# A change to a kernel

A Trainium2 kernel in raw Bass. Each change is traced through the code before it is run; then its result is given, and at the end why.

## The inputs

From the reference program:

~~~python
kernel_name = 'mk_adaln_ffn_d1_seqx_r4_d3d012'
_drawn_inputs = setup_inputs
def setup_inputs(seed: int=0):
    np.random.seed(seed)
    _w = jnp.asarray
    def _rec_inputs():
        import jax
        import jax.numpy as jnp
        _rk = jax.random.key(seed)
        x = -1.394e-06 + 0.9999 * jax.random.normal(jax.random.fold_in(_rk, 1), (4, 512, 512), jnp.float32)
        _lenS = 512 - jax.random.randint(jax.random.fold_in(_rk, 7), (4,), 0, max(1, 512 // 4) + 1, jnp.int32)
        _lenS2 = 512 - jax.random.randint(jax.random.fold_in(_rk, 8), (4,), 0, max(1, 512 // 4) + 1, jnp.int32)
        cond_2048 = -0.00499425 + 1.0058 * jax.random.normal(jax.random.fold_in(_rk, 11), (4, 512), jnp.float32)
        return (x, cond_2048)
    x, cond_2048 = _rec_inputs()
    def _L0_cond_setup():
        import jax, jax.numpy as jnp
        import numpy as np
        B, T, D = (16, 128, 512)
        key = jax.random.key(seed)
        k0, k1, k2, k3 = jax.random.split(key, 4)
        scale = 1.0 / np.sqrt(D)
        return {'initial_state': jax.random.normal(k0, (B, D), jnp.float32), 'inputs': jax.random.normal(k1, (B, T, D), jnp.float32), 'W_ih': jax.random.normal(k2, (D, 3 * D), jnp.float32) * scale, 'W_hh': jax.random.normal(k3, (D, 3 * D), jnp.float32) * scale, 'b_ih': jnp.zeros((3 * D,), jnp.float32), 'b_hh': jnp.zeros((3 * D,), jnp.float32)}
    _L0_cond_all = _L0_cond_setup()
    _L0_cond_in = {k: v for k, v in _L0_cond_all.items() if k in ('W_ih', 'W_hh', 'b_ih', 'b_hh')}
    del _L0_cond_all
    def _L0_ffn_setup():
        import jax, jax.numpy as jnp
        import numpy as np
        B, T, D, E, H = (4, 512, 512, 4, 2048)
        TOPK = 2
        CAPACITY_FACTOR = 1
        key = jax.random.key(seed)
        k0, k1, k2, k3 = jax.random.split(key, 4)
        x = jax.random.normal(k0, (B, T, D), dtype=jnp.float32)
        Wg = jax.random.normal(k1, (D, E), dtype=jnp.float32) * 0.02
        bg = jnp.zeros((E,), dtype=jnp.float32)
        W1 = jax.random.normal(k2, (E, D, H), dtype=jnp.float32) * (1.0 / np.sqrt(D))
        W2 = jax.random.normal(k3, (E, H, D), dtype=jnp.float32) * (1.0 / np.sqrt(H))
        return {'x': x, 'Wg': Wg, 'bg': bg, 'W1': W1, 'W2': W2}
    _L0_ffn_all = _L0_ffn_setup()
    _L0_ffn_in = {k: v for k, v in _L0_ffn_all.items() if k in ('Wg', 'bg', 'W1', 'W2')}
    del _L0_ffn_all
    return {'x': x, 'cond_2048': cond_2048, 'L0_cond_W_ih': _L0_cond_in['W_ih'], 'L0_cond_W_hh': _L0_cond_in['W_hh'], 'L0_cond_b_ih': _L0_cond_in['b_ih'], 'L0_cond_b_hh': _L0_cond_in['b_hh'], 'L0_ffn_Wg': _L0_ffn_in['Wg'], 'L0_ffn_bg': _L0_ffn_in['bg'], 'L0_ffn_W1': _L0_ffn_in['W1'], 'L0_ffn_W2': _L0_ffn_in['W2']}
def setup_inputs(seed=0):
    import zlib
    import numpy as np
    out = dict(_drawn_inputs(seed))
    spreads = {'L0_cond_b_ih': (0.0, 0.1), 'L0_cond_b_hh': (0.0, 0.1), 'L0_ffn_bg': (0.0, 0.1)}
    factors = {'cond_2048': 3.948}
    for name, (base, spread) in spreads.items():
        noise = np.random.default_rng([zlib.crc32(name.encode()), seed]).standard_normal(out[name].shape)
        drawn = base * np.exp(spread * noise) if base else spread * noise
        out[name] = jnp.asarray(drawn.astype(out[name].dtype))
    for name, factor in factors.items():
        out[name] = (out[name] * factor).astype(out[name].dtype)
    return out
~~~

## The kernel

This version passes the check below. Parts that the changes do not touch are left out, as marked.

~~~python
from contextlib import ExitStack
import numpy as np
import concourse.bass as bass
from concourse import mybir
ALU = mybir.AluOpType
ACT = mybir.ActivationFunctionType
AX = mybir.AxisListType
RMAX = bass.bass_isa.ReduceOp.max
F32 = mybir.dt.float32
F16 = mybir.dt.float16
BF16 = mybir.dt.bfloat16
I32 = mybir.dt.int32
P = 128
SEG = 16
BURN = 8
ROUGH = 20
FILLED = 24
TOL = float(2.0 ** -20)
SCALE_TO = 10
HIDDEN_TO = float(2.0 ** -16)
WHH, STATE, W1, W2, WIH, X0, BIAS, X1 = range(8)
SEARCH_BITS = 3
SEARCH_PASSES = 10
def gru_moe(nc, x, x_t, cond_t, w_ih, w_hh, b_ih, b_hh, wg, bg, w1, w2, hs_rows, out):
    NB, T, D = x.shape
    N = NB * T
    E, _, H = w1.shape
    CAP = N // E
    L = T // SEG
    COLS = NB * SEG
    KD = D // P
    KH = H // P
    NT = N // P
    NG = CAP // P
    ROW = D + E
    GCOLS = 512
    NC_ = N // GCOLS
    STEPS_C = GCOLS // COLS
    NCAND = 2 ** SEARCH_BITS
    GI_RING = 3
    assert 2 * COLS == P and KD == 4 and NC_ == 4 and STEPS_C == BURN == 8 and NG == 4 and E == 4
    with ExitStack() as ctx:
        def sb(name, shape, dt=F32):
            return ctx.enter_context(nc.sbuf_tensor(name, shape, dt))
        def sem(name):
            return ctx.enter_context(nc.semaphore(name))
        ps = ctx.enter_context(nc.psum_tensor("ps", [P, 8, 512], F32))
# ... lines 48 to 52 left out
        CHUNK_GI = 3 * KD * GCOLS
        gi_rz = big[:, :].bitcast(F16).rearrange("p (n j q) -> p n j q", n=NC_, j=KD)[:, :, :, 0:4 * GCOLS].rearrange(
            "p n j (i g c) -> p n j i g c", i=2, g=2)
        WM = KD * H
# ... lines 57 to 62 left out
        def take(n):
            later[0] += n
            return big[:, later[0] - n:later[0]]
# ... lines 66 to 72 left out
        CHUNKS, CHUNK = 4, WM // 4
# ... lines 74 to 82 left out
        HID_RING = 4
# ... lines 84 to 86 left out
        gone = [KD * 3 * D]
        def gru_tmp(n):
            gone[0] += n
            return wa[:, gone[0] - n:gone[0]]
        rz = gru_tmp(2 * KD * COLS).rearrange("p (j g c) -> p j g c", j=KD, g=2)
        rn = gru_tmp(KD * COLS).rearrange("p (j c) -> p j c", j=KD)
        cand_in = gru_tmp(KD * COLS).rearrange("p (j c) -> p j c", j=KD)
        cand = gru_tmp(KD * COLS).rearrange("p (j c) -> p j c", j=KD)
        zh = gru_tmp(KD * COLS).rearrange("p (j c) -> p j c", j=KD)
        zh_s = zh[:, :, :].rearrange("p j (b s) -> p j b s", s=SEG)
        assert gone[0] <= KD * H
        ocand = sb("ocand", [P, KD, COLS])
        ocand_s = ocand[:, :, :].rearrange("p j (b s) -> p j b s", s=SEG)
        halves = sb("halves", [P, 2, KD, 2, COLS], F16)
        halves_s = halves[:, :, :, :, :].rearrange("p d k i (b s) -> p d k i b s", s=SEG)
        diag = sb("diag", [P, 2, P], BF16)
        carried = sb("carried", [P, 2, KD, COLS])
        gap = wb[:, 0:KD * COLS]
        gap_s = gap.rearrange("p (k b s) -> p k b s", k=KD, s=SEG)
# ... lines 106 to 109 left out
        before = sb("before", [P, P], BF16)
# ... lines 111 to 120 left out
        scale = sb("scale", [P, 8])
# ... lines 122 to 136 left out
        neg_scale = sb("neg_scale", [P, 1])
# ... lines 138 to 155 left out
        slot_no = sb("slot_no", [P, CAP], F16)
        tok_id = sb("tok_id", [P, NT], F16)
        idx = sb("idx", [P, NG], I32)
        idx_out = sb("idx_out", [P, NG], I32)
        p_out = sb("p_out", [P, NG])
        turn = sb("turn", [P, KD, P + E])
        turn_ps = ps[:, :, 0:2 * (P + E)].rearrange("p (n b) (k c) -> p n b k c", b=2, k=2)
        gate_ps = ps[:, 0:4, 0:3 * COLS].rearrange("p j (g c) -> p j g c", g=3)
        names = """small_loaded out_init consts_pool consts_dve bias_ready
             gi_mm gi_high gi_low gi_kept diag_ready sig_done gates_known gi_known x_known wih_high wih_split whh_high x_high x_split peak_ready peak_known chain whh_ready zh_done warmed high_ready state_done low_ready last_low_ready gates_mm rn_done
            candin_ready tanh_done ocand_done start_saved check_a worst_ready worst_mm flag_ready
            gru_over turned probs_in rows_copied rows_stored steps_made exp_in exp_done
            above_ready turn_ready shares_added chunk_peaks total_mm masks_ready eq_mm sel_ready pos_mm pos_ready slots_ready list_mm idx_ready
            gathered tok_turned tokT_ready ffn1_mm hid_ready ffn2_mm y_ready scattered latched w_peak w_peak_all w_scaled w_high w_low prep hid_made hid_high y_scaled tok_high
            tables sp_waited pool_waited dve_waited pe_waited act_waited pool_consts""".split()
        S = {name: sem(name) for name in names}
        S["stage_loaded"] = [sem(f"stage_loaded_{c}") for c in range(4)]
        S["wih_loaded"] = [sem(f"wih_loaded_{g}") for g in range(3)]
        S["whh_loaded"] = [sem(f"whh_loaded_{k}") for k in range(KD)]
# ... lines 175 to 177 left out
        wih_src = w_ih.rearrange("(k p) m -> p k m", p=P)
        w_src = {W1: w1.rearrange("e (c p) h -> e p c h", p=P),
                 W2: w2.rearrange("e (c k p) d -> e p c k d", p=P, c=CHUNKS)}
        rows_dst = hs_rows.rearrange("(c n v) d -> v c n d", v=2, c=COLS)
        ROWS_B = 4
        HIGH, LOW = 0, 1
        W2_SPLIT_AT = (4, 6, 8, 10)
        PRODUCTS = ((HIGH, HIGH), (HIGH, LOW), (LOW, HIGH))
        INJECT = 2
        ORDER = ((INJECT, 0, 0), (INJECT, 1, 0), (HIGH, 1, 0), (INJECT, 2, 0), (HIGH, 0, 0), (HIGH, 2, 0),
                 (INJECT, 3, 0), (HIGH, 0, 1), (HIGH, 1, 1), (LOW, 1, 0), (HIGH, 2, 1), (LOW, 2, 0),
                 (LOW, 0, 0), (HIGH, 2, 2), (HIGH, 1, 2), (HIGH, 0, 2), (LOW, 1, 1), (LOW, 0, 1),
                 (HIGH, 0, 3), (LOW, 0, 2), (LOW, 0, 3), (LOW, 2, 2), (LOW, 1, 2), (HIGH, 1, 3),
                 (LOW, 1, 3), (LOW, 2, 3), (LOW, 2, 1), (HIGH, 2, 3), (HIGH, 3, 0), (LOW, 3, 0),
                 (HIGH, 3, 2), (HIGH, 3, 3), (HIGH, 3, 1), (LOW, 3, 2), (LOW, 3, 3), (LOW, 3, 1))
        FILLS = (13, 2, 2, 1)
        FILL_STEP = sum(FILLS)
        GI_MMS = 12 * KD * 3
        assert FILL_STEP * STEPS_C == GI_MMS
        CHUNK_ORDER = (3, 0, 1, 2)
        WHH_PIECES = 3 * KD
        WHH_AT = {5: (0, 1), 6: (2, 3), 7: (4, 5), 8: (6, 7), 13: (8, 9), 14: (10,), 15: (11,)}
        GI_TO = float(2.0 ** -16)
        BIAS_TO = float(2.0 ** -8)
        LOW_BY = "PPDD"
        POOL_LOWS = LOW_BY.count("P")
        TILES = tuple((CHUNK_ORDER[0], m) for m in range(12)) + tuple(
            (c, 4 * g + j) for c in CHUNK_ORDER[1:] for j in range(KD) for g in range(3))
        def rz_count(t):
            return sum(m < 8 for _, m in TILES[:t])
        def split_by(i):
            return 12 + 3 * (i + (i % STEPS_C == STEPS_C - 1)) // 2
        def x_scale(q):
            return scale[:, X1:X1 + 1] if q else scale[:, X0:X0 + 1]
        def made(i):
            return KD * i
        def lows(i):
            return KD * (i - ROUGH)
        MADE_ROUND, STEPS_ROUND = KD * (L + 1), KD * L
        FIRST = BURN + L
        MADE_F, LOWS_F, STEPS_F = made(FIRST), lows(FIRST), KD * FIRST
# ... lines 219 to 260 left out
        def _(pe):
            def bank_free(t):
                if t >= 4:
                    pe.wait_ge(S["gi_kept"], t - 3)
            pe.wait_ge(S["x_loaded"][0], 16)
            for m in range(12):
# ... lines 267 to 269 left out
                for k in range(KD):
                    mm = pe.matmul(ps[:, 4 + m % 4, :], wih_sb[:, k, m * P:(m + 1) * P], x_first[:, k, :],
                                   start=(k == 0), stop=(k == KD - 1))
                mm.then_inc(S["gi_mm"], 1)
            def fill(first, last):
                for n in range(first, last):
# ... lines 276 to 280 left out
                    if left == 0:
                        if n % GI_MMS == 0:
                            pe.wait_ge(S["wih_split"], KD)
                            pe.wait_ge(S["x_split"], KD * (q + 1))
                        bank_free(tile)
                    mm = pe.matmul(ps[:, 4 + tile % 4, :], wih_parts[:, w, k, m * P:(m + 1) * P],
# ... lines 287 to 289 left out
            def unit(h, j, k, src, products, stop):
                for w in products:
                    for g in range(3):
                        mm = pe.matmul(gate_ps[:, j, g, :], whh_parts[:, k, w, (4 * g + j) * P:(4 * g + j + 1) * P],
                                       halves[:, src, k, h, :], start=False,
                                       stop=(stop and w == products[-1]), skip_group_check=True)
                if stop:
                    mm.then_inc(S["gates_mm"], 1)
            def inject(j, c, cols, parts, steps):
                pe.wait_ge(S["rn_done"], steps + j + 1)
                for part in parts:
                    pe.matmul(gate_ps[:, j, 0:2, :], diag[:, 1 if c in (1, 2) else 0, :], gi_rz[:, c, j, part, :, cols],
                              start=(part == HIGH), stop=False, skip_group_check=True)
            def place(i):
                return (i // STEPS_C + CHUNK_ORDER[0]) % NC_, slice(i % STEPS_C * COLS, (i % STEPS_C + 1) * COLS)
            def gates_rough(src, i):
                n = FILL_STEP * i
                for k in range(KD):
                    fill(n + sum(FILLS[:k]), n + sum(FILLS[:k + 1]))
                    if k == 0 and i % STEPS_C == 0:
                        pe.wait_ge(S["gi_high"], 8 * (i // STEPS_C) + 8)
                    pe.wait_ge(S["high_ready"], made(i) + k + 1)
                    for j in range(KD):
                        if k == 0:
                            inject(j, *place(i), (HIGH,), KD * i)
                        unit(HIGH, j, k, src, (HIGH,), k == KD - 1)
# ... lines 316 to 346 left out
            def run(base, low_base, steps):
                for c in range(NC_):
                    with pe.Fori(0, STEPS_C // 2) as i:
                        for u in range(2):
                            done = KD * STEPS_C * c + 4 * u
                            gates(u, c, bass.ds(2 * COLS * i + u * COLS, COLS), base + 8 * i + done,
                                  low_base + 8 * i + done, steps + 8 * i + done)
            def any_apart(count):
                pe.wait_ge(S["worst_ready"], count)
                pe.matmul(ps[0:1, 4, 0:1], worst[:, 2:3], ones[:, 0:1], start=True, stop=True).then_inc(S["worst_mm"], 1)
# ... lines 357 to 369 left out
            def states_of(n, k):
                return hs[:, k, 2 * n + 1:2 * n + 3, :].rearrange("p l c -> p (l c)")
# ... lines 372 to 403 left out
            def token_list(e):
                for n in range(NT):
                    pe.wait_ge(S["slots_ready"], NT * e + n + 1)
                    for g in range(NG):
                        mm = pe.matmul(ps[:, 6, g:g + 1], slots[:, n, g * P:(g + 1) * P], tok_id[:, n:n + 1],
                                       start=(n == 0 and g == 0), stop=(n == NT - 1), skip_group_check=True)
                mm.then_inc(S["list_mm"], 1)
            def turn_tokens(e):
                pe.wait_ge(S["gathered"], 16 * NG * e + 16 * NG)
                for g in range(NG):
                    for k in range(KD):
                        mm = pe.transpose(ps[:, 4 + g, k * P:(k + 1) * P], tokrow[:, g, k * P:(k + 1) * P],
                                          ident[:, :])
                    mm.then_inc(S["tok_turned"], 1)
# ... lines 418 to 449 left out
        def _(act):
# ... lines 451 to 458 left out
            act.wait_ge(S["bias_ready"], 1)
            def wih_high(k):
                act.activation(wih_parts[:, HIGH, k, :], wih_sb[:, k, :], ACT.Copy,
                               scale=scale[:, WIH:WIH + 1]).then_inc(S["wih_high"], 1)
            def whh_high(k):
                act.activation(whh_parts[:, k, HIGH, :], whh_sb[:, k, :], ACT.Copy,
                               scale=scale[:, WHH:WHH + 1]).then_inc(S["whh_high"], 1)
            def x_high(q, k):
                if q > 0 and k == 0:
                    act.wait_ge(S["x_split"], KD * q)
                act.activation(x_parts[:, q, HIGH, k, :], xT[:, q + 1, k, :], ACT.Copy,
                               scale=x_scale(q)).then_inc(S["x_high"], 1)
            def keep_tile(t, q, sc, g_sc):
                c, m = TILES[t]
                act.wait_ge(S["gi_mm"], t + 1)
                if m < 8:
                    if rz_count(t) >= GI_RING:
                        act.wait_ge(S["gi_low"], rz_count(t) - GI_RING + 1)
                    act.activation(gi_full[:, rz_count(t) % GI_RING, :], ps[:, 4 + t % 4, :], ACT.Identity,
                                   bias=bias_gi[:, q, m:m + 1], scale=sc).then_inc(S["gi_kept"], 1)
                else:
                    act.activation(gi[:, c, m % 4, 2, :], ps[:, 4 + t % 4, :], ACT.Identity, bias=bsum_g[:, m:m + 1],
                                   scale=g_sc).then_inc(S["gi_kept"], 1)
            def first_tile(m):
                keep_tile(m, 0, gi_scale[:, 0:1], gates_scale[:, 0:1])
                if m < 8:
                    act.wait_ge(S["gi_kept"], m + 1)
                    rz_high(m)
            def rz_high(t):
                c, m = TILES[t]
                act.activation(gi_rz[:, c, m % 4, HIGH, m // 4, :], gi_full[:, rz_count(t) % GI_RING, :], ACT.Copy
                               ).then_inc(S["gi_high"], 1)
            def tile(t):
                q = 1 if TILES[t][0] in (1, 2) else 0
                keep_tile(t, q, GI_TO, un_gi[:, q:q + 1])
            act.wait_ge(S["x_known"], 1)
            for m in range(4):
                first_tile(m)
# ... lines 497 to 504 left out
            first_tile(6)
            act.wait_ge(S["gates_known"], 1)
            whh_high(0)
            first_tile(7)
            whh_high(1)
            whh_high(2)
            first_tile(8)
            whh_high(3)
            for m in range(9, 12):
                first_tile(m)
            def step(base):
                def sig(j):
                    act.wait_ge(S["gates_mm"], base + j + 1)
                    act.activation(rz[:, j, :, :], gate_ps[:, j, 0:2, :], ACT.Sigmoid,
                                   scale=un_gates[:, 0:1]).then_inc(S["sig_done"], 1)
                def tanh(j):
                    act.wait_ge(S["candin_ready"], base + j + 1)
                    act.activation(cand[:, j, :], cand_in[:, j, :], ACT.Tanh,
                                   scale=un_gates[:, 0:1]).then_inc(S["tanh_done"], 1)
                for f, j in ((sig, 0), (sig, 1), (sig, 2), (tanh, 0), (tanh, 1), (sig, 3), (tanh, 2), (tanh, 3)):
                    f(j)
            act.wait_ge(S["gi_known"], 1)
            for i in range(FIRST + L):
                step(KD * i)
                if i == 2 * STEPS_C:
                    act.wait_ge(S["whh_ready"], WHH_PIECES)
                if i >= FILLED:
                    continue
                for t in range(12 + 3 * i // 2, 12 + 3 * (i + 1) // 2):
# ... lines 534 to 536 left out
            def run(steps, n):
                with act.Fori(0, n // 2) as i:
                    for u in range(2):
                        step(steps + 8 * i + 4 * u)
# ... lines 541 to 557 left out
            def w_high(which, c, order):
                if c == 0:
                    act.wait_ge(S["w_scaled"], order + 1)
                act.activation(w_parts[which][:, HIGH, c * CHUNK:(c + 1) * CHUNK], stage[:, c * CHUNK:(c + 1) * CHUNK],
                               ACT.Copy, scale=scale[:, which:which + 1]).then_inc(S["w_high"], 1)
            def tokens_high(e):
                for g in range(NG):
                    act.wait_ge(S["tok_turned"], NG * e + g + 1)
                    act.copy(tokT[:, HIGH, :, g * P:(g + 1) * P],
                             ps[:, 4 + g, :].rearrange("p (k c) -> p k c", k=KD)).then_inc(S["tok_high"], 1)
            def hidden(e):
                for m in range(KH):
                    act.wait_ge(S["ffn1_mm"], KH * e + m + 1)
                    if m >= HID_RING:
                        act.wait_ge(S["hid_ready"], KH * e + m - HID_RING + 1)
                    act.activation(hid_full[:, m % HID_RING, :], ps[:, m % 2, :], ACT.Gelu,
                                   scale=un_hid_in[:, 0:1]).then_inc(S["hid_made"], 1)
                    act.wait_ge(S["hid_made"], KH * e + m + 1)
                    act.activation(hid[:, HIGH, m, :], hid_full[:, m % HID_RING, :], ACT.Copy,
                                   scale=hid_scale[:, 0:1]).then_inc(S["hid_high"], 1)
                    if m in W2_SPLIT_AT:
                        w_high(W2, W2_SPLIT_AT.index(m), 2 * e + 1)
# ... lines 580 to 589 left out
        def _(pool):
# ... lines 591 to 597 left out
            pool.affine_select(out=columns, in_=columns, compare_op=ALU.is_ge, fill=1.0, base=-COLS,
                               pattern=[[0, 2], [-1, COLS]], channel_multiplier=1).then_inc(S["pool_consts"], 1)
            pool.wait_ge(S["pool_consts"], 3)
            pool.memset(before[0:COLS, :], 0.0).then_inc(S["pool_consts"], 1)
            pool.wait_ge(S["pool_consts"], 4)
            pool.affine_select(out=columns[0:COLS], in_=columns[0:COLS], compare_op=ALU.is_ge, fill=1.0, base=0,
                               pattern=[[0, 2], [-1, COLS]], channel_multiplier=1).then_inc(S["consts_pool"], 1)
            pool.wait_ge(S["consts_pool"], 2)
            pool.iota(slot_no[:, :], [[1, CAP]], base=0, channel_multiplier=0,
# ... lines 607 to 625 left out
            pool.tensor_tensor(warm[:, :], ones[:, 0:1], ones[:, 0:1], ALU.mult).then_inc(S["warmed"], 1)
            def step(before, after, dst, base, low):
                def carry(j):
                    pool.wait_ge(S["sig_done"], base + (j + 1))
                    if not isinstance(base, int):
                        pool.sem_inc(S["pool_waited"], 1)
                    pool.tensor_tensor(zh[:, j, :], rz[:, j, 1, :], before(j), ALU.mult).then_inc(S["zh_done"], 1)
                def low_part(j):
                    pool.wait_ge(S["state_done"], base + (j + 1 - KD * (ROUGH - 1)))
                    if not isinstance(base, int):
                        pool.sem_inc(S["pool_waited"], 1)
                    pool.tensor_tensor(halves[:, dst, j, LOW, :], after(j), halves[:, dst, j, HIGH, :], ALU.subtract
                                       ).then_inc(S["low_ready"], 1 + (KD - POOL_LOWS if j == POOL_LOWS - 1 else 0))
# ... lines 639 to 643 left out
            def held(i):
                if i < ROUGH:
                    return lambda j: halves[:, i % 2, j, HIGH, :]
                if i < FIRST:
                    return lambda j: carried[:, i % 2, j, :]
                return lambda j: hs[:, j, i - FIRST, :]
            def kept(l):
                return lambda j: hs[:, j, bass.ds(l, 1), :].rearrange("p o c -> p (o c)")
            for i in range(FIRST + L):
                step(held(i), held(i + 1), 1 - i % 2, KD * i, i >= ROUGH - 1)
            def run(steps):
                with pool.Fori(0, L // 2) as i:
                    for u in range(2):
                        step(kept(2 * i + u), kept(2 * i + (u + 1)), 1 - u, steps + 8 * i + 4 * u, True)
# ... lines 658 to 667 left out
            def gather(e):
                pool.wait_ge(S["idx_ready"], e + 1)
                pool.sem_inc(S["pool_waited"], 1)
                for g in range(NG):
                    pool.indirect_dma_start(
                        out=tokrow[:, g, :], out_offset=None, in_=hs_rows,
                        in_offset=bass.IndirectOffsetOnAxis(ap=idx[:, g:g + 1], axis=0)).then_inc(S["gathered"], 16)
            def scatter(e, g):
                pool.wait_ge(S["y_ready"], NG * e + g + 1)
                pool.sem_inc(S["pool_waited"], 1)
                pool.indirect_dma_start(
                    out=out.rearrange("b t d -> (b t) d"),
                    out_offset=bass.IndirectOffsetOnAxis(ap=idx_out[:, g:g + 1], axis=0),
                    in_=y[:, g, :], in_offset=None, compute_op=ALU.add).then_inc(S["scattered"], 16)
            def peak_of(which, order):
                pool.wait_ge(S["w_peak"], order + 1)
                pool.sem_inc(S["pool_waited"], 1)
                pool.partition_all_reduce(peak_all[:, which:which + 1], peak[:, which:which + 1], P, RMAX
                                          ).then_inc(S["w_peak_all"], 1)
# ... lines 687 to 704 left out
        def _(dve):
# ... lines 706 to 711 left out
            dve.sem_inc(S["rn_done"], KD)
# ... lines 713 to 724 left out
            def link(ins):
                link_n[0] += 1
                ins.then_inc(S["chain"], 1)
                dve.wait_ge(S["chain"], link_n[0])
            def pow2(cols):
                link(dve.tensor_scalar(peak_all[:, cols], peak_all[:, cols], 1e-30, None, ALU.max))
                link(dve.tensor_scalar(unscale[:, cols].bitcast(I32), peak_all[:, cols].bitcast(I32), 0x7F800000, None,
                                       ALU.bitwise_and))
                dve.tensor_scalar(scale[:, cols].bitcast(I32), unscale[:, cols].bitcast(I32), -1.0,
                                  float((254 + SCALE_TO) << 23), ALU.mult, ALU.add)
                link(dve.tensor_scalar(unscale[:, cols].bitcast(I32), unscale[:, cols].bitcast(I32),
                                       -float(SCALE_TO << 23), None, ALU.add))
# ... lines 737 to 752 left out
            dve.sem_inc(S["peak_ready"], 1)
# ... lines 754 to 761 left out
            def gi_scales(q):
                link(dve.scalar_tensor_tensor(gi_scale[:, q:q + 1], scale[:, WIH:WIH + 1], GI_TO,
                                              scale[:, X0 if q == 0 else X1:(X0 if q == 0 else X1) + 1],
                                              ALU.mult, ALU.mult))
                link(dve.tensor_scalar(bias_gi[:, q, :], bsum[:, 0:8], gi_scale[:, q:q + 1], None, ALU.mult))
            gi_scales(0)
            dve.sem_inc(S["x_known"], 1)
            def rz_high(t):
                c, m = TILES[t]
                dve.wait_ge(S["gi_kept"], t + 1)
                dve.tensor_copy(gi_rz[:, c, m % 4, HIGH, m // 4, :], gi_full[:, rz_count(t) % GI_RING, :]
                                ).then_inc(S["gi_high"], 1)
            def rz_low(t):
                c, m = TILES[t]
                dve.wait_ge(S["gi_high"], rz_count(t + 1))
                dve.tensor_tensor(gi_rz[:, c, m % 4, LOW, m // 4, :], gi_full[:, rz_count(t) % GI_RING, :],
                                  gi_rz[:, c, m % 4, HIGH, m // 4, :], ALU.subtract).then_inc(S["gi_low"], 1)
            for m in range(4):
                rz_low(m)
            def wih_low(k):
                dve.wait_ge(S["wih_high"], k + 1)
                dve.scalar_tensor_tensor(wih_parts[:, LOW, k, :], wih_sb[:, k, :], scale[:, WIH:WIH + 1],
                                         wih_parts[:, HIGH, k, :], ALU.mult, ALU.subtract).then_inc(S["wih_split"], 1)
            def x_low(qk):
                q, k = qk
                dve.wait_ge(S["x_high"], KD * q + k + 1)
                dve.scalar_tensor_tensor(x_parts[:, q, LOW, k, :], xT[:, q + 1, k, :],
                                         x_scale(q),
                                         x_parts[:, q, HIGH, k, :], ALU.mult, ALU.subtract).then_inc(S["x_split"], 1)
            for k in range(KD):
                dve.wait_ge(S["whh_loaded"][k], 16)
# ... lines 793 to 800 left out
            dve.sem_inc(S["peak_ready"], 1)
            wih_low(KD - 1)
            rz_low(6)
            dve.wait_ge(S["peak_known"], 2)
            pow2(slice(WHH, STATE + 1))
            dve.tensor_tensor(un_gates[:, :], unscale[:, WHH:WHH + 1], unscale[:, STATE:STATE + 1], ALU.mult)
# ... lines 807 to 810 left out
            dve.sem_inc(S["gates_known"], 1)
# ... lines 812 to 818 left out
            dve.sem_inc(S["peak_ready"], 1)
            dve.wait_ge(S["peak_known"], 3)
            link(dve.tensor_tensor(peak_all[:, X1:X1 + 1], peak_all[:, X1:X1 + 1], bias_room[:, :], ALU.max))
            pow2(slice(X1, X1 + 1))
# ... lines 823 to 829 left out
            dve.sem_inc(S["diag_ready"], 1)
            dve.sem_inc(S["gi_known"], 1)
            def whh_low(n):
                k, g = divmod(n, 3)
                cols = slice(g * D, (g + 1) * D)
                dve.wait_ge(S["whh_high"], k + 1)
                dve.scalar_tensor_tensor(whh_parts[:, k, LOW, cols], whh_sb[:, k, cols], scale[:, WHH:WHH + 1],
                                         whh_parts[:, k, HIGH, cols], ALU.mult, ALU.subtract).then_inc(S["whh_ready"], 1)
            def step(gi_n, after, src, base, low, moved=False, between=()):
                dst = 1 - src
# ... lines 840 to 843 left out
                else:
                    old = lambda a, j: a[:, j, :]
                    ocand_, zh_ = ocand, zh
                    high_of = lambda j: halves[:, dst, j, HIGH, :]
                def reset(j):
                    dve.wait_ge(S["sig_done"], base + j + 1)
                    dve.scalar_tensor_tensor(rn[:, j, :], gate_ps[:, j, 2, :], bhn_s[:, j:j + 1], rz[:, j, 0, :],
                                             ALU.add, ALU.mult).then_inc(S["rn_done"], 1)
                def candidate_in(j):
                    dve.wait_ge(S["rn_done"], base + (KD + j + 1))
                    dve.tensor_tensor(cand_in[:, j, :], rn[:, j, :], gi_n(j), ALU.add).then_inc(S["candin_ready"], 1)
                def one_less_z(j):
                    dve.wait_ge(S["tanh_done"], base + j + 1)
                    dve.scalar_tensor_tensor(ocand[:, j, :], rz[:, j, 1, :], -1.0, cand[:, j, :],
                                             ALU.add, ALU.mult).then_inc(S["ocand_done"], 1)
                def blend(j):
                    dve.wait_ge(S["zh_done"], base + j + 1)
                    dve.wait_ge(S["ocand_done"], base + j + 1)
                    dve.scalar_tensor_tensor(high_of(j), old(ocand_, j), neg_scale[:, 0:1], old(zh_, j),
                                             ALU.mult, ALU.add).then_inc(S["high_ready"], 1)
                def keep_state(j):
                    dve.scalar_tensor_tensor(after(j), old(ocand_, j), neg_scale[:, 0:1], old(zh_, j),
                                             ALU.mult, ALU.add).then_inc(S["state_done"], 1)
                def first_column(after_too):
                    if after_too:
                        link(dve.tensor_scalar(hs_s[:, :, 0, :, 0:1], h0[:, :, :].unsqueeze(3),
                                               scale[:, STATE:STATE + 1], None, ALU.mult))
                    link(dve.tensor_scalar(halves_s[:, dst, :, HIGH, :, 0:1], h0[:, :, :].unsqueeze(3),
                                           scale[:, STATE:STATE + 1], None, ALU.mult))
                def other_work(j):
                    for f, n in between:
                        f(n)
                def low_part(j):
                    dve.wait_ge(S["state_done"], base + (j + 1 - KD * (ROUGH - 1)))
                    whole = hs[:, j, 0, :] if moved else after(j)
                    dve.tensor_tensor(halves[:, dst, j, LOW, :], whole, halves[:, dst, j, HIGH, :], ALU.subtract
                                      ).then_inc(S["last_low_ready"], 1 + (POOL_LOWS if j == KD - 1 else 0))
                exact = ((reset, 0), (candidate_in, 0), (reset, 1), (candidate_in, 1), (reset, 2),
                         (one_less_z, 0), (candidate_in, 2), (blend, 0), (keep_state, 0), (one_less_z, 1),
                         (reset, 3), (blend, 1), (candidate_in, 3), (one_less_z, 2), (keep_state, 1), (blend, 2),
                         (one_less_z, 3), (keep_state, 2), (blend, 3), (keep_state, 3), (low_part, 2),
                         (low_part, 3))
                rough = ((reset, 0), (candidate_in, 0), (reset, 1), (candidate_in, 1), (one_less_z, 0), (reset, 2),
                         (blend, 0), (candidate_in, 2), (one_less_z, 1), (reset, 3), (blend, 1), (candidate_in, 3),
                         (one_less_z, 2), (blend, 2), (one_less_z, 3), (blend, 3), (other_work, 0))
                for n, (f, j) in enumerate(exact if low else rough):
                    f(j)
                    if moved and n == 0:
                        first_column(low)
                if low:
                    other_work(0)
            def shift(count, ends, starts, starts_all):
                for k in range(KD):
                    ins = dve.tensor_copy(starts(k), ends(k))
                ins.then_inc(S["start_saved"], 1)
                dve.wait_ge(S["start_saved"], 3 * count + 1)
                dve.tensor_copy(halves[:, 0, :, HIGH, :], starts_all).then_inc(S["start_saved"], 1)
                dve.wait_ge(S["start_saved"], 3 * count + 2)
                dve.sem_inc(S["high_ready"], KD)
                dve.tensor_tensor(halves[:, 0, :, LOW, :], starts_all, halves[:, 0, :, HIGH, :],
                                  ALU.subtract).then_inc(S["start_saved"], 1)
                dve.wait_ge(S["start_saved"], 3 * count + 3)
                dve.sem_inc(S["low_ready"], KD)
                dve.sem_inc(S["last_low_ready"], KD)
            def next_start(count):
                shift(count, lambda k: hs_s[:, k, L, :, 0:SEG - 1], lambda k: hs_s[:, k, 0, :, 1:SEG],
                      hs[:, :, 0, :])
            for i in range(FIRST + L):
# ... lines 912 to 914 left out
                if s == 0 and i <= FILLED:
                    dve.wait_ge(S["gi_kept"], 12 * (q + 1))
                if moved and i == FIRST - 1:
                    after = lambda j: hs_s[:, j, 0, :, 1:SEG]
# ... lines 919 to 932 left out
            def run(steps):
                with dve.Fori(0, NC_) as c:
                    with dve.Fori(0, STEPS_C // 2) as i:
                        for u in range(2):
                            slot = STEPS_C * c + 2 * i + (u + 1)
                            step(lambda j, u=u: gi[:, bass.ds(c, 1), j, 2, bass.ds(2 * COLS * i + u * COLS, COLS)
                                                   ].rearrange("p o c -> p (o c)"),
                                 lambda j, slot=slot: hs[:, j, bass.ds(slot, 1), :].rearrange(
                                     "p k o c -> p (k o) c" if isinstance(j, slice) else "p o c -> p (o c)"),
                                 u, steps + KD * STEPS_C * c + 8 * i + 4 * u, True)
            def check(count):
                dve.wait_ge(S["low_ready"], count * MADE_ROUND + (LOWS_F + MADE_ROUND))
                dve.wait_ge(S["state_done"], count * STEPS_ROUND + (STEPS_F + STEPS_ROUND - KD * (ROUGH - 1)))
                for k in range(KD):
                    dve.tensor_tensor(gap_s[:, k, :, 0:SEG - 1], hs_s[:, k, L, :, 0:SEG - 1], hs_s[:, k, 0, :, 1:SEG],
                                      ALU.subtract)
                dve.tensor_reduce(worst[:, 1:2], hs[:, :, L, :], AX.XY, ALU.max, apply_absolute_value=True
                                  ).then_inc(S["check_a"], 2)
                dve.wait_ge(S["check_a"], 4 * count + 2)
                dve.tensor_reduce(worst[:, 0:1], gap_s[:, :, :, 0:SEG - 1], AX.XYZ, ALU.max, apply_absolute_value=True
                                  ).then_inc(S["check_a"], 1)
                dve.wait_ge(S["check_a"], 4 * count + 3)
                dve.scalar_tensor_tensor(worst[:, 2:3], worst[:, 1:2], TOL, worst[:, 0:1],
                                         ALU.mult, ALU.is_lt).then_inc(S["worst_ready"], 1)
                next_start(count)
                dve.wait_ge(S["worst_mm"], count + 1)
                dve.tensor_copy(flag[0:1, bass.ds(count, 1)], ps[0:1, 4, 0:1]).then_inc(S["check_a"], 1)
                dve.wait_ge(S["check_a"], 4 * count + 4)
                dve.sem_inc(S["dve_waited"], 1)
            check(0)
# ... lines 963 to 972 left out
            PREPS = 4
            def find_peak(which, order):
                for c in range(CHUNKS):
                    chunk_max(which, c, order)
                whole_max(which, order)
            def chunk_max(which, c, order):
                dve.wait_ge(S["stage_loaded"][c], 16 * order + 16)
                dve.tensor_reduce(chunk_peak[:, c:c + 1], stage[:, c * CHUNK:(c + 1) * CHUNK], AX.X, ALU.max,
                                  apply_absolute_value=True).then_inc(S["chunk_peaks"], 1)
            def whole_max(which, order):
                dve.wait_ge(S["chunk_peaks"], CHUNKS * order + CHUNKS)
                dve.tensor_reduce(peak[:, which:which + 1], chunk_peak[:, :], AX.X, ALU.max).then_inc(S["w_peak"], 1)
            def set_scale(which, order):
# ... lines 986 to 994 left out
                dve.tensor_scalar(unscale[:, col].bitcast(I32), unscale[:, col].bitcast(I32),
                                  -float(SCALE_TO << 23), None, ALU.add).then_inc(S["prep"], 1)
                dve.wait_ge(S["prep"], PREPS * order + 3)
            def w1_scales(order):
                dve.tensor_tensor(un_hid_in[:, :], unscale[:, W1:W1 + 1], unscale[:, STATE:STATE + 1], ALU.mult)
                dve.scalar_tensor_tensor(hid_scale[:, :], scale[:, W1:W1 + 1], HIDDEN_TO, scale[:, STATE:STATE + 1],
                                         ALU.mult, ALU.mult).then_inc(S["prep"], 1)
                dve.wait_ge(S["prep"], PREPS * order + 4)
                dve.sem_inc(S["w_scaled"], 1)
            def w2_scales(order):
                dve.scalar_tensor_tensor(un_y[:, :], un_hid_in[:, :], 1.0 / HIDDEN_TO, unscale[:, W2:W2 + 1],
                                         ALU.mult, ALU.mult).then_inc(S["prep"], 1)
                dve.wait_ge(S["prep"], PREPS * order + 4)
                dve.sem_inc(S["w_scaled"], 1)
            def w_low(which, c, order):
                dve.wait_ge(S["w_high"], CHUNKS * order + c + 1)
                cols = slice(c * CHUNK, (c + 1) * CHUNK)
                dve.scalar_tensor_tensor(w_parts[which][:, LOW, cols], stage[:, cols], scale[:, which:which + 1],
                                         w_parts[which][:, HIGH, cols], ALU.mult, ALU.subtract).then_inc(S["w_low"], 2)
# ... lines 1014 to 1021 left out
            for n in range(NT):
                dve.wait_ge(S["turned"], n + 1)
                dve.tensor_reduce(lg[:, n, :], turn_ps[:, n % 4, :, :, P:P + E].rearrange("p b k e -> p e b k"), AX.XY,
                                  ALU.add).then_inc(S["shares_added"], 1)
                if n % 4 == 3 and n < NT - 1:
                    chunk_max(W1, n // 4, 0)
# ... lines 1028 to 1071 left out
                dve.tensor_reduce(thr[:, :], keep[:, :, :], AX.X, ALU.max).then_inc(S["chain"], 1)
# ... lines 1073 to 1091 left out
            def one_hot(e, blocks):
                for n in blocks:
                    dve.tensor_scalar(slots[:, n, :], slot_no[:, :], pos[:, bass.ds(e, 1), n:n + 1].rearrange("p o n -> p (o n)"),
                                      None, ALU.is_equal).then_inc(S["slots_ready"], 1)
            def make_idx(e):
                dve.wait_ge(S["list_mm"], e + 1)
                dve.tensor_copy(idx[:, :], ps[:, 6, 0:NG]).then_inc(S["idx_ready"], 1)
            def tokens_low(e):
                for g in range(NG):
                    dve.wait_ge(S["tok_high"], NG * e + g + 1)
                    dve.tensor_tensor(tokT[:, LOW, :, g * P:(g + 1) * P],
                                      ps[:, 4 + g, :].rearrange("p (k c) -> p k c", k=KD),
                                      tokT[:, HIGH, :, g * P:(g + 1) * P], ALU.subtract).then_inc(S["tokT_ready"], 1)
            def latch(e):
                dve.tensor_copy(idx_out[:, :], idx[:, :])
                dve.tensor_copy(p_out[:, :], tokrow[:, :, bass.ds(D + e, 1)].rearrange("p g o -> p (g o)")
                                ).then_inc(S["latched"], 1)
                dve.wait_ge(S["latched"], e + 1)
            def hidden_low(e, m):
                dve.wait_ge(S["hid_high"], KH * e + m + 1)
                dve.scalar_tensor_tensor(hid[:, LOW, m, :], hid_full[:, m % HID_RING, :], hid_scale[:, 0:1],
                                         hid[:, HIGH, m, :], ALU.mult, ALU.subtract).then_inc(S["hid_ready"], 1)
            def weigh(e, g):
                dve.wait_ge(S["ffn2_mm"], NG * e + g + 1)
                dve.tensor_scalar(y[:, g, :], ps[:, 2 + g % 2, :], un_y[:, 0:1], p_out[:, g:g + 1],
                                  ALU.mult, ALU.mult).then_inc(S["y_ready"], 1)
            def first_product(e, last):
                for m in range(KH):
                    hidden_low(e, m)
                    if m < 4 and not last:
                        one_hot(e + 1, range(4 * m, 4 * m + 4))
                    if m in W2_SPLIT_AT:
                        w_low(W2, W2_SPLIT_AT.index(m), 2 * e + 1)
                    if m == 12 and not last:
                        make_idx(e + 1)
# ... lines 1127 to 1173 left out
def kernel(**inputs):
# ... lines 1175 to 1178 left out
    for name, a in laid_out(inputs).items():
        a = np.ascontiguousarray(a)
        arrays[f"in_{name}"] = a
        args.append(nc.dram_tensor(f"in_{name}", a.shape, mybir.dt.from_np(a.dtype), kind="ExternalInput").ap())
    shape = inputs['x'].shape
    experts = inputs['L0_ffn_Wg'].shape[1]
    hs_rows = nc.dram_tensor("hs_rows", (shape[0] * shape[1], shape[2] + experts), F32, kind="Internal").ap()
    out = nc.dram_tensor("out_0", shape, F32, kind="ExternalOutput").ap()
# ... lines 1187 to 1190 left out
~~~

## The check

Each version is built for the chip and then run in the instruction-level simulator with its race detector on. The run must end, and the outputs must be finite and agree with the reference within bounds. A version can fail by a data race, a semaphore race, a deadlock, NaN or inf, wrong values, a read of memory that it has not written, or a refusal by the build. The simulator fills memory that was never written with NaN and refuses most reads of bytes that still belong to an earlier tile.

## Change 1, to the kernel above

~~~diff
--- before.py
+++ after.py
@@ -93,6 +93,7 @@
         cand_in = gru_tmp(KD * COLS).rearrange("p (j c) -> p j c", j=KD)
         cand = gru_tmp(KD * COLS).rearrange("p (j c) -> p j c", j=KD)
         zh = gru_tmp(KD * COLS).rearrange("p (j c) -> p j c", j=KD)
+        wz = sb("wz", [P, KD, COLS])
         zh_s = zh[:, :, :].rearrange("p j (b s) -> p j b s", s=SEG)
         assert gone[0] <= KD * H
         ocand = sb("ocand", [P, KD, COLS])
@@ -162,7 +163,7 @@
         turn_ps = ps[:, :, 0:2 * (P + E)].rearrange("p (n b) (k c) -> p n b k c", b=2, k=2)
         gate_ps = ps[:, 0:4, 0:3 * COLS].rearrange("p j (g c) -> p j g c", g=3)
         names = """small_loaded out_init consts_pool consts_dve bias_ready
-             gi_mm gi_high gi_low gi_kept diag_ready sig_done gates_known gi_known x_known wih_high wih_split whh_high x_high x_split peak_ready peak_known chain whh_ready zh_done warmed high_ready state_done low_ready last_low_ready gates_mm rn_done
+             gi_mm gi_high gi_low gi_kept diag_ready sig_done wz_done gates_known gi_known x_known wih_high wih_split whh_high x_high x_split peak_ready peak_known chain whh_ready zh_done warmed high_ready state_done low_ready last_low_ready gates_mm rn_done
             candin_ready tanh_done ocand_done start_saved check_a worst_ready worst_mm flag_ready
             gru_over turned probs_in rows_copied rows_stored steps_made exp_in exp_done
             above_ready turn_ready shares_added chunk_peaks total_mm masks_ready eq_mm sel_ready pos_mm pos_ready slots_ready list_mm idx_ready
@@ -184,12 +185,12 @@
         W2_SPLIT_AT = (4, 6, 8, 10)
         PRODUCTS = ((HIGH, HIGH), (HIGH, LOW), (LOW, HIGH))
         INJECT = 2
-        ORDER = ((INJECT, 0, 0), (INJECT, 1, 0), (HIGH, 1, 0), (INJECT, 2, 0), (HIGH, 0, 0), (HIGH, 2, 0),
-                 (INJECT, 3, 0), (HIGH, 0, 1), (HIGH, 1, 1), (LOW, 1, 0), (HIGH, 2, 1), (LOW, 2, 0),
-                 (LOW, 0, 0), (HIGH, 2, 2), (HIGH, 1, 2), (HIGH, 0, 2), (LOW, 1, 1), (LOW, 0, 1),
-                 (HIGH, 0, 3), (LOW, 0, 2), (LOW, 0, 3), (LOW, 2, 2), (LOW, 1, 2), (HIGH, 1, 3),
-                 (LOW, 1, 3), (LOW, 2, 3), (LOW, 2, 1), (HIGH, 2, 3), (HIGH, 3, 0), (LOW, 3, 0),
-                 (HIGH, 3, 2), (HIGH, 3, 3), (HIGH, 3, 1), (LOW, 3, 2), (LOW, 3, 3), (LOW, 3, 1))
+        ORDER = ((INJECT, 0, 0), (INJECT, 1, 0), (INJECT, 2, 0), (HIGH, 1, 0), (HIGH, 2, 0), (HIGH, 0, 0),
+                 (LOW, 0, 0), (HIGH, 1, 1), (LOW, 1, 0), (HIGH, 2, 1), (INJECT, 3, 0), (HIGH, 0, 1),
+                 (HIGH, 1, 2), (LOW, 1, 1), (LOW, 2, 1), (HIGH, 0, 2), (LOW, 0, 1), (HIGH, 0, 3),
+                 (LOW, 0, 2), (LOW, 0, 3), (HIGH, 1, 3), (LOW, 1, 3), (LOW, 1, 2), (LOW, 2, 0),
+                 (HIGH, 2, 3), (LOW, 2, 2), (LOW, 2, 3), (HIGH, 2, 2), (LOW, 3, 0), (LOW, 3, 3),
+                 (HIGH, 3, 3), (LOW, 3, 1), (HIGH, 3, 0), (LOW, 3, 2), (HIGH, 3, 1), (HIGH, 3, 2))
         FILLS = (13, 2, 2, 1)
         FILL_STEP = sum(FILLS)
         GI_MMS = 12 * KD * 3
@@ -199,7 +200,7 @@
         WHH_AT = {5: (0, 1), 6: (2, 3), 7: (4, 5), 8: (6, 7), 13: (8, 9), 14: (10,), 15: (11,)}
         GI_TO = float(2.0 ** -16)
         BIAS_TO = float(2.0 ** -8)
-        LOW_BY = "PPDD"
+        LOW_BY = "DDDD"
         POOL_LOWS = LOW_BY.count("P")
         TILES = tuple((CHUNK_ORDER[0], m) for m in range(12)) + tuple(
             (c, 4 * g + j) for c in CHUNK_ORDER[1:] for j in range(KD) for g in range(3))
@@ -517,11 +518,16 @@
                     act.wait_ge(S["gates_mm"], base + j + 1)
                     act.activation(rz[:, j, :, :], gate_ps[:, j, 0:2, :], ACT.Sigmoid,
                                    scale=un_gates[:, 0:1]).then_inc(S["sig_done"], 1)
+                def kept_of(j):
+                    act.wait_ge(S["sig_done"], base + j + 1)
+                    act.activation(wz[:, j, :], rz[:, j, 1, :], ACT.Identity, bias=scale[:, STATE:STATE + 1],
+                                   scale=neg_scale[:, 0:1]).then_inc(S["wz_done"], 1)
                 def tanh(j):
                     act.wait_ge(S["candin_ready"], base + j + 1)
                     act.activation(cand[:, j, :], cand_in[:, j, :], ACT.Tanh,
                                    scale=un_gates[:, 0:1]).then_inc(S["tanh_done"], 1)
-                for f, j in ((sig, 0), (sig, 1), (sig, 2), (tanh, 0), (tanh, 1), (sig, 3), (tanh, 2), (tanh, 3)):
+                for f, j in ((sig, 0), (sig, 1), (kept_of, 0), (sig, 2), (tanh, 0), (kept_of, 1), (tanh, 1), (sig, 3),
+                             (kept_of, 2), (tanh, 2), (kept_of, 3), (tanh, 3)):
                     f(j)
             act.wait_ge(S["gi_known"], 1)
             for i in range(FIRST + L):
@@ -854,16 +860,14 @@
                     dve.tensor_tensor(cand_in[:, j, :], rn[:, j, :], gi_n(j), ALU.add).then_inc(S["candin_ready"], 1)
                 def one_less_z(j):
                     dve.wait_ge(S["tanh_done"], base + j + 1)
-                    dve.scalar_tensor_tensor(ocand[:, j, :], rz[:, j, 1, :], -1.0, cand[:, j, :],
-                                             ALU.add, ALU.mult).then_inc(S["ocand_done"], 1)
+                    dve.wait_ge(S["wz_done"], base + j + 1)
+                    dve.tensor_tensor(ocand[:, j, :], wz[:, j, :], cand[:, j, :], ALU.mult).then_inc(S["ocand_done"], 1)
                 def blend(j):
                     dve.wait_ge(S["zh_done"], base + j + 1)
                     dve.wait_ge(S["ocand_done"], base + j + 1)
-                    dve.scalar_tensor_tensor(high_of(j), old(ocand_, j), neg_scale[:, 0:1], old(zh_, j),
-                                             ALU.mult, ALU.add).then_inc(S["high_ready"], 1)
+                    dve.tensor_tensor(high_of(j), old(ocand_, j), old(zh_, j), ALU.add).then_inc(S["high_ready"], 1)
                 def keep_state(j):
-                    dve.scalar_tensor_tensor(after(j), old(ocand_, j), neg_scale[:, 0:1], old(zh_, j),
-                                             ALU.mult, ALU.add).then_inc(S["state_done"], 1)
+                    dve.tensor_tensor(after(j), old(ocand_, j), old(zh_, j), ALU.add).then_inc(S["state_done"], 1)
                 def first_column(after_too):
                     if after_too:
                         link(dve.tensor_scalar(hs_s[:, :, 0, :, 0:1], h0[:, :, :].unsqueeze(3),
@@ -880,9 +884,9 @@
                                       ).then_inc(S["last_low_ready"], 1 + (POOL_LOWS if j == KD - 1 else 0))
                 exact = ((reset, 0), (candidate_in, 0), (reset, 1), (candidate_in, 1), (reset, 2),
                          (one_less_z, 0), (candidate_in, 2), (blend, 0), (keep_state, 0), (one_less_z, 1),
-                         (reset, 3), (blend, 1), (candidate_in, 3), (one_less_z, 2), (keep_state, 1), (blend, 2),
-                         (one_less_z, 3), (keep_state, 2), (blend, 3), (keep_state, 3), (low_part, 2),
-                         (low_part, 3))
+                         (low_part, 0), (blend, 1), (reset, 3), (candidate_in, 3), (one_less_z, 2),
+                         (keep_state, 1), (blend, 2), (low_part, 1), (one_less_z, 3), (keep_state, 2), (blend, 3),
+                         (keep_state, 3), (low_part, 2), (low_part, 3))
                 rough = ((reset, 0), (candidate_in, 0), (reset, 1), (candidate_in, 1), (one_less_z, 0), (reset, 2),
                          (blend, 0), (candidate_in, 2), (one_less_z, 1), (reset, 3), (blend, 1), (candidate_in, 3),
                          (one_less_z, 2), (blend, 2), (one_less_z, 3), (blend, 3), (other_work, 0))
~~~

### Trace

1. The hunks in order.
 (a) New SBUF buffer `wz`, [P, KD, COLS] fp32, with KD=4 and COLS=64: 1 KiB per partition.
 (b) New semaphore `wz_done`.
 (c) `ORDER` of the exact step's matmuls rearranged (PE, gate banks 0-3).
 (d) `LOW_BY` "PPDD" becomes "DDDD", so `POOL_LOWS` goes from 2 to 0. It is used in Pool's and DVE's `low_part`, on `low_ready` and `last_low_ready`.
 (e) ACT's `step` gains `kept_of(j)`, which reads `rz`, writes `wz` and increments `wz_done`.
 (f) DVE's `one_less_z`, `blend` and `keep_state` become plain `tensor_tensor`.
 (g) DVE's `exact` list gains `(low_part, 0)` and `(low_part, 1)` and moves `(reset, 3)`.

2. Hunk (a). The bytes are 4*64*4 = 1024 per partition. The total cannot be formed from the printed lines and the growth is small. `wz` has its own allocation, so it is not aliased with `wa` or `wb`. Its only writer is `kept_of`. Its only reader is `one_less_z`, behind `dve.wait_ge(S["wz_done"], base + j + 1)`. One increment per j makes 4 per step against bases of 4i, so the counts agree: step 0 waits for 1..4, step 71 for 285..288.

3. Hunk (e), operands. `kept_of` computes Identity(neg_scale*z + scale). The Trainium skill's ScalarE page gives `func(scale * in + bias)` with per-partition [128,1] pointers allowed for both, so the form is legal. It lists cheap functions such as copy and identity as present in every table set, so Sigmoid and Tanh bring no missing-function risk. `scale[:, STATE]` is written by `pow2(slice(WHH, STATE + 1))` before `gates_known`, and ACT waits for `gi_known` before its steps. The line that writes `neg_scale` is not printed; the old `blend` already read that name in every step.

4. Does `kept_of` read `rz` before `sig` has landed it? `act.wait_ge(S["sig_done"], base + j + 1)` orders it. Can the next step's `kept_of(j)` overwrite `wz` while DVE still reads it? The next `sig(j)` waits for `gates_mm`. Those matmuls need `high_ready` for all four k, and `blend(j)` increments that only after `ocand_done` for j, which is raised by the reader of `wz`. The same chain covers `rz`. No race there.

5. Hunk (f), arithmetic. Before: ocand = (z-1)*cand, then ocand*(-s) + zh, where `neg_scale` by its name and use is -s. After: wz = s - s*z, ocand = s(1-z)*cand, then ocand + zh. The result is algebraically the same, and s is a power of two from `pow2`, so s - s*z rounds as 1-z does. All operands of the `tensor_tensor` forms lie in SBUF. In the moved case both `ocand_` and `zh_` go through the same `old`, partly left out. The values agree.

6. Hunk (c). For j=0 the new list has HIGH 0,1,2,3 and LOW 0,1,2,3. For j=1, j=2 and j=3 it also has all eight. Four injects bring it to 36 entries, as before. Each `(INJECT, j, 0)` precedes the first unit of its j: j=3 is injected at entry 11 and first used by `(LOW, 3, 0)` at entry 29. `inject` has the first HIGH part with `start=True`, so bank j is cleared before its sums. How `gates` finds the stop unit and the semaphore per k is left out. The last unit of j was of varied kinds in the old order also (`(LOW, 0, 3)`, `(HIGH, 2, 3)`), so no fixed kind is visible as a requirement.

7. Hunk (g): does a wait precede its own cause on DVE? `(keep_state, 0)` precedes `(low_part, 0)`. At i=19, base=76, the wait is 76 + 1 - 76 = 1 on `state_done`, which `keep_state(0)` raises. `low_part(1)` needs 2, after `keep_state(1)`. At i=71, base=284, it needs 209 and 210, and 52 earlier exact steps have given 208. `blend(j)` is issued before `keep_state(j)` on DVE's FIFO, so the HIGH half is behind the same count. `reset(3)` now follows `blend(1)`; that blend needs `tanh(1)` and `kept_of(1)`, both ahead of `sig(3)` on ACT. No cycle. For the moved step `whole = hs[:, j, 0, :]` includes the column that `first_column` wrote, under `link`.

8. Hunk (d), DVE side. `1 + (POOL_LOWS if j == KD - 1 else 0)` gives 1+1+1+1 = 4 per step on `last_low_ready`. Before, it was 1 + 3 = 4. That total is kept.

9. Hunk (d), Pool side. Who now raises `low_ready`? The printed increments are Pool's `low_part`, with `1 + (KD - POOL_LOWS if j == POOL_LOWS - 1 else 0)`, and `shift`, with `dve.sem_inc(S["low_ready"], KD)`. Before: j=0 gave 1 and j=1 gave 1 + 2, so 4 per exact step. Now `POOL_LOWS - 1` is -1, which no j equals, so the top-up never happens. If Pool calls `low_part` for its own parts only, it makes no call and adds 0. If it still called it for j = 0 and 1, it would add 2 per step and write the same `halves` LOW bytes as DVE. The five lines that call it (639 to 643) are left out, so which one holds is not printed.

10. Who waits on `low_ready`? `check(count)` opens with `dve.wait_ge(S["low_ready"], count * MADE_ROUND + (LOWS_F + MADE_ROUND))`, which the diff does not touch. With L=32 and FIRST=40: LOWS_F = 4*(40-20) = 80, MADE_ROUND = 4*33 = 132, so `check(0)` needs 212. In the old version Pool's exact steps are i=19..71, 53 steps of 4 = 212, an exact match, so all of it came from Pool's `low_part`.

11. Can something else supply the 212? `shift` adds KD inside `next_start(count)`, which `check` calls after the wait. DVE's new `low_part` raises only `last_low_ready`. So the printed increments leave `low_ready` at 0, or at most 53*2 = 106 with hard-coded calls. Both are under 212. DVE then stays at the head of `check(0)`, never writes `worst`, never raises `worst_ready`, and PE's `any_apart` waits for it in turn. Only an unprinted Pool increment for the zero case could alter this.

12. Weighing. The new ACT work, the arithmetic, the matmul order and DVE's list close. The switch to "DDDD" takes away the only printed source of `low_ready` ahead of the wait in `check(0)`, which still waits for 212 on every schedule. A Pool/DVE write race on `halves` is only possible under one reading of unseen lines. The forecast is a hang of DVE at `check(0)` after the 72 unrolled steps, with doubt resting on lines 639 to 643.

Verdict before the run: it deadlocks (chance of passing: 24 in 100).

### Result

The version deadlocked.

~~~text
DeadlockException: Deadlock detected!
simulate(): machine quiescent with 9 timeline(s) still parked — deadlock:
  Core 0: DVE waits for an instruction of its own.
  The program has branches, so an instruction said to be still to come may never run.
  Core 0: DVE is stuck at I-20850 (EventSemaphore, just before kernel.py:951): low_ready (Sem128) is 0 and must be >= 212. DVE I-20870 (EventSemaphore, just before kernel.py:963) would add 4, but comes 15 instructions after this wait, on the same engine; 1 more instruction would add to it.
  Core 0: PE is stuck at I-10439 (Matmult, kernel.py:357): worst_ready (Sem137) is 0 and must be >= 1. DVE I-20859 (TensorScalarPtr, kernel.py:959) would add 1, but comes 7 instructions after I-20850, where DVE is stuck; 1 more instruction would add to it.
  Core 0: PL is stuck at I-16712 (EventSemaphore, just before kernel.py:666): flag_ready (Sem139) is 0 and must be >= 1. DVE I-20876 (EventSemaphore, just before kernel.py:968) would add 1, but comes 19 instructions after I-20850, where DVE is stuck; 1 more instruction would add to it.
  Core 0: ACT is stuck at I-15693 (EventSemaphore, just before kernel.py:549): flag_ready (Sem139) is 0 and must be >= 1. DVE I-20876 (EventSemaphore, just before kernel.py:968) would add 1, but comes 19 instructions after I-20850, where DVE is stuck; 1 more instruction would add to it.
  Core 0: SP is stuck at I-66 (DMACopy, kernel.py:246): gru_over (Sem140) is 0 and must be >= 1. DVE I-21243 (EventSemaphore, just before kernel.py:1020) would add 1, but comes 171 instructions after I-20850, where DVE is stuck.
~~~

## Trying a fix

Steps 9 to 11 found this fault: `check(0)` waits for 212 on `low_ready` (Sem128), which is 0, as at kernel.py:951. The repair can count DVE's `low_part` work, and `last_low_ready` already carries that same total, including KD from `shift`.

~~~diff
--- before.py
+++ after.py
@@ -946,5 +946,5 @@
                                  u, steps + KD * STEPS_C * c + 8 * i + 4 * u, True)
             def check(count):
-                dve.wait_ge(S["low_ready"], count * MADE_ROUND + (LOWS_F + MADE_ROUND))
+                dve.wait_ge(S["last_low_ready"], count * MADE_ROUND + (LOWS_F + MADE_ROUND))
                 dve.wait_ge(S["state_done"], count * STEPS_ROUND + (STEPS_F + STEPS_ROUND - KD * (ROUGH - 1)))
                 for k in range(KD):
~~~

The 53 exact steps before `check(0)` each give 4 on `last_low_ready`, so 212 is met by work issued earlier on DVE. Each later round adds 4 from `shift` and 128 from its steps, which is `MADE_ROUND`. The stuck engines all hang behind this wait. The risk is a left-out wait on `low_ready` in a later phase, or a race that the hang hid. PE already passed the unrolled steps, which speaks against the first. Chance of passing: 85 in 100.

The patched version passed the check.

The run confirms that `check(0)`, and any later round that it reached, get past the changed wait and that the outputs agree; the patched version was not run on a chip. The patch cures the fault. `dve.sem_inc(S["low_ready"], KD)` in `shift` keeps raising a semaphore with no printed waiter left; whether it could go rests on left-out lines, such as those of PE's `gates`.

## Why change 1 failed

The rule, a wait never reaches its value when its only remaining increment stands behind it in the same queue, comes from the code and the message. Before the change, Pool's `low_part` for j = 1 topped up `low_ready` by `KD - POOL_LOWS`, so another engine supplied the whole count. A chip would hang as well, though this is not run; the Trainium skill's page on debugging hangs lists unsatisfiable semaphore waits as a cause.

The trace in hindsight. The forecast was right. Steps 9 to 11 decided it, and their numbers hold when recounted.

Steps 9 and 11 left open whether Pool's unprinted calls still ran. The value 0 in the message settles that they added nothing, so the possible write race between Pool and DVE on `halves` did not exist; the patched version does not have it either, as its repair touches only `check`. Step 6 left the stop unit and per-k waits in `gates` open; DVE reaching `check(0)` and the later pass settle them for the simulator.

To carry over. When a change moves work from one engine to another and with it the semaphore increments, find every wait on the old semaphore, including those outside the edited step, and recount what can still raise it before that wait.
